# A change to a kernel

A Trainium2 kernel in raw Bass. Each change is traced through the code before it is run; then its result is given, and at the end why.

## The inputs

From the reference program:

~~~python
kernel_name = 'mk_xattn_ffn_d2_seqx_r8_f35d84'
~~~

The reference program's inputs, by name, type and shape:

~~~text
x: float32 [32, 128, 128]
ctx_1024: float32 [32, 77, 128]
L0_xattn_Wq: float32 [128, 128]
L0_xattn_bq: float32 [128]
L0_xattn_Wk: float32 [128, 128]
L0_xattn_bk: float32 [128]
L0_xattn_Wv: float32 [128, 128]
L0_xattn_bv: float32 [128]
L0_xattn_Wo: float32 [128, 128]
L0_xattn_bo: float32 [128]
L0_ffn_Wg: float32 [128, 16]
L0_ffn_w1: float32 [16, 128, 512]
L0_ffn_w2: float32 [16, 512, 128]
L1_ffn_W_up: float32 [512, 128]
L1_ffn_W_down: float32 [128, 512]
L1_ffn_W_q: float32 [512, 128]
L1_ffn_keys: float32 [4, 64, 2, 64]
L1_ffn_down_embed: float32 [512, 128]
L1_ffn_up_embed: float32 [512, 128]
~~~

## The kernel

This version passes the check below. Parts that the changes do not touch are left out, as marked.

~~~python
from contextlib import ExitStack
import numpy as np
import concourse.bass as bass
from concourse import mybir
F32 = mybir.dt.float32
BF16 = mybir.dt.bfloat16
U32 = mybir.dt.uint32
ALU = mybir.AluOpType
ACT = mybir.ActivationFunctionType
AXX = mybir.AxisListType.X
P = 128
D = 128
NT = 32
BT = 4
NB = NT // BT
NI = NB // 2
TK = 77
HEADS_A = 16
DH = D // HEADS_A
KJ = TK // HEADS_A
KA = KJ * HEADS_A
NE = 16
CAP = NT * P // NE
F = 512
FC = F // P
NBUF = 4
HP = 4
NK = 64
TOP = 8
PE_N = 512
XI = PE_N // NK
LATE = 4
SUMS = TOP + (TOP - 1) * LATE
DENSE = XI * NK
WIDE = DENSE + SUMS
HD = 1
EPS = 1e-5
MASKED = -1e30
DUMP = NT * P
class Steps:
    def __init__(self, eng, sem):
        self.eng, self.sem, self.n = eng, sem, 0
    def turn(self):
        self.eng.sem_clear(self.sem)
        self.n = 0
    def mark(self, ins):
        ins.then_inc(self.sem, 1)
        self.n += 1
        return self.n
    def need(self, n):
        self.eng.wait_ge(self.sem, n)
    def __call__(self, ins):
        self.need(self.mark(ins))
def program(nc, a):
    with ExitStack() as ctx:
        def sb(name, shape, dt=F32):
            return ctx.enter_context(nc.sbuf_tensor(f"{name}_sb", shape, dt))
        def sem(name):
            return ctx.enter_context(nc.semaphore(name))
        bank = [ctx.enter_context(nc.psum_tensor(f"bank{n}", [P, 512], F32)) for n in range(8)]
        two = range(2)
# ... lines 62 to 66 left out
        before = sb("before", [P, P], BF16)
# ... lines 68 to 152 left out
        tail = [sb(f"tail{p}", [P, 1]) for p in two]
        w_t = [sb(f"w_t{p}", [P, FC, P]) for p in two]
        wts_a, wts_d, wts_z, ctx_in = sem("wts_a"), sem("wts_d"), sem("wts_z"), sem("ctx_in")
        held = sem("held")
        consts, pool_steps, dve_steps = sem("consts"), sem("pool_steps"), sem("dve_steps")
# ... lines 158 to 160 left out
        (stat_ready, rstd_ready, xn_ready, xnt_mm, xnt_ready, kv_mm, km_ready, vm_ready, g_mm, g_ready, u_mm, u_ready,
         sc_mm, shift_ready, exp_ready, attn_ready, at_mm, at_ready, o_mm, x1_ready, xh_ready, xht_mm, xht_ready,
         lg_mm, lshift_ready, lexp_ready, oh_ready, carry_ready, loc_mm, loc_read, rows_ready) = map(sem, (
            "stat_ready rstd_ready xn_ready xnt_mm xnt_ready kv_mm km_ready vm_ready g_mm g_ready u_mm u_ready "
            "sc_mm shift_ready exp_ready attn_ready at_mm at_ready o_mm x1_ready xh_ready xht_mm xht_ready "
            "lg_mm lshift_ready lexp_ready oh_ready carry_ready loc_mm loc_read rows_ready").split())
        xh_free = sem("xh_free")
        scattered = [sem(f"scattered{p}") for p in two]
        w_in = [sem(f"w_in{b}") for b in range(NBUF)]
        xe_in = [sem(f"xe_in{b}") for b in range(NBUF)]
        xet_mm, xet_ready, h_mm, h_lo, h_hi, y_mm, y_ready = map(sem, "xet_mm xet_ready h_mm h_lo h_hi y_mm y_ready".split())
        y_out = [sem(f"y_out{p}") for p in two]
        made_row_ready = sem("made_row_ready")
        gathered = [sem(f"gathered{p}") for p in two]
        (x2_ready, cstat_ready, crstd_ready, cxn_ready, cxnt_mm, cxnt_ready, csc_mm, cmax_ready, cexp_ready, cpt_mm,
         cpt_ready, co_mm, x3_ready) = map(sem, (
            "x2_ready cstat_ready crstd_ready cxn_ready cxnt_mm cxnt_ready csc_mm cmax_ready cexp_ready cpt_mm "
            "cpt_ready co_mm x3_ready").split())
        (down_mm, xt3_mm, xt3_ready, cxh_ready, sim_mm, sim_ready, score_mm, score_ready, up_mm, h1_ready, near_ready, vv_ready,
         best_ready, bexp_ready, pp_ready, masked_ready, weigh_dve, weigh_pool, silu_ready, tail_ready, wt_mm, wt_ready,
         out_mm, x4_ready) = map(sem, (
            "down_mm xt3_mm xt3_ready cxh_ready sim_mm sim_ready score_mm score_ready up_mm h1_ready near_ready vv_ready "
            "best_ready bexp_ready pp_ready masked_ready weigh_dve weigh_pool silu_ready tail_ready wt_mm wt_ready "
            "out_mm x4_ready").split())
        xt_in = [sem(f"xt_in{p}") for p in two]
        stored = [sem(f"stored{p}") for p in two]
        block = ctx.enter_context(nc.Block())
        def load_expert(eng, e, b):
            eng.dma_start(w1[b][:, :], a["w1"][bass.ds(e, 1), :, :].rearrange("o m f -> m (o f)")).then_inc(w_in[b], 16)
            eng.dma_start(w2[b][:, :, :], a["w2"][bass.ds(e, 1), :, :].rearrange("o (c f) m -> f (o c) m", c=FC)
                          ).then_inc(w_in[b], 16)
        x_rows = a["x"].rearrange("b t d -> t b d")
        out_rows = a["out"].rearrange("b t d -> t b d")
        def begin(eng, sems, by=1):
            for s in sems:
                eng.sem_inc(s, by)
        def hold(eng, s, value):
            eng.wait_ge(s, value)
            eng.sem_inc(held, 1)
        @block.sync
        def _(sp):
            begin(sp, (*x_in, *xe_in, *y_out, *xt_in), 16)
            for t, name in ((wk_t, "wk_t"), (wv_t, "wv_t"), (wq, "wq"), (wo_t, "wo_t")):
                sp.dma_start(t[:, :], a[name]).then_inc(wts_a, 16)
            with sp.Fori(0, NI) as i:
                for p in two:
                    sp.wait_ge(x_in[p], 16 + 32 * i)
                    sp.dma_start(x_all[:, bass.ds(i * 2 * BT + p * BT, BT), :],
                                 x_rows[:, bass.ds(i * 2 * BT + p * BT, BT), :]).then_inc(x_in[p], 16)
                    sp.dma_start(ctx_t[:, bass.ds(i * 2 * BT + p * BT, BT), :],
                                 a["ctx_t"][:, bass.ds(i * 2 * BT + p * BT, BT), :]).then_inc(x_in[p], 16)
            for p in two:
                sp.wait_ge(scattered[p], 16 * BT * NI)
            def experts(i, more):
                for b in range(NBUF):
                    sp.wait_ge(xe_in[b], 16 + 16 * i)
                    sp.wait_ge(xet_mm, 1 + NBUF * i)
                    sp.dma_start(xe[b][:, :, :],
                                 a["slots"][bass.ds(i * NBUF * CAP + b * CAP, CAP), :].rearrange("(s p) d -> p s d", p=P)
                                 ).then_inc(xe_in[b], 16)
                for b in range(NBUF):
                    sp.wait_ge(y_ready, 1 + NBUF * i + b + 1)
                    sp.dma_start(a["made"][bass.ds(i * NBUF * CAP + b * CAP, CAP), :].rearrange("(s p) d -> p s d", p=P),
                                 ye[b % 2][:, :, :]).then_inc(y_out[b % 2], 16)
                    if more:
                        load_expert(sp, i * NBUF + NBUF + b, b)
            with sp.Fori(0, NE // NBUF - 1) as i:
                experts(i, True)
            experts(NE // NBUF - 1, False)
            def load_d(i):
                for p in two:
                    sp.wait_ge(up_mm, 1 + 2 * i)
                    sp.wait_ge(xt_in[p], 16 + 16 * i)
                    sp.dma_start(xt[p][:, :], x3_t[:, bass.ds(i * 2 + p, 1), :].rearrange("d o t -> d (o t)")
                                 ).then_inc(xt_in[p], 16)
            def store_d(i):
                for p in two:
                    sp.wait_ge(x4_ready, 1 + 2 * i + p + 1)
                    sp.dma_start(out_rows[:, bass.ds(i * 2 + p, 1), :],
                                 x_all[:, bass.ds(i * 2 + p, 1), :]).then_inc(stored[p], 16)
            sp.wait_ge(xt3_ready, 1 + NB)
            load_d(0)
            load_d(1)
            with sp.Fori(2, NT // 2) as i:
                load_d(i)
                store_d(i - 2)
            store_d(NT // 2 - 2)
            store_d(NT // 2 - 1)
            for p in two:
                sp.wait_ge(stored[p], 16 * (NT // 2))
        @block.gpsimd
        def _(pool):
            begin(pool, (xh_free,))
            step = Steps(pool, pool_steps)
            step(pool.memset(ident[:, :], 0.0))
# ... lines 256 to 277 left out
            step(pool.iota(iota_e[:, :], [[1, NE]], 0, 0, True))
            step(pool.iota(dump_row[:, :], [[P, NT]], DUMP, 1, True))
            step(pool.memset(carry[:, :], 0.0))
            pool.nop().then_inc(consts, 1)
            pool.wait_ge(zeroed, 64)
            def root(ready, dst, src, done):
                pool.wait_ge(*ready)
                pool.tensor_tensor(dst, src, minus_half[:, 0:BT], ALU.pow).then_inc(done, 1)
            with pool.Fori(0, NI) as i:
# ... lines 287 to 290 left out
                for p in two:
                    hold(pool, rows_ready, 2 * i + p + 1)
                    for t in range(BT):
                        pool.indirect_dma_start(out=a["slots"], out_offset=bass.IndirectOffsetOnAxis(
                            ap=scatter_row[p][:, t:t + 1], axis=0), in_=xh[p][:, t, :], in_offset=None
                        ).then_inc(scattered[p], 16)
                for p in two:
# ... lines 298 to 301 left out
            def gathers(i):
                for p in two:
                    pool.wait_ge(x2_ready, 1 + 2 * i)
                    pool.tensor_copy(made_row[p][:, :], gather_row[:, bass.ds(i * 2 * BT + p * BT, BT)]).then_inc(made_row_ready, 1)
                    hold(pool, made_row_ready, 2 * i + p + 1)
                    for t in range(BT):
                        pool.indirect_dma_start(out=yg[p][:, t, :], out_offset=None, in_=a["made"],
                                                in_offset=bass.IndirectOffsetOnAxis(
                            ap=made_row[p][:, t:t + 1], axis=0)
                        ).then_inc(gathered[p], 16)
            def roots_c(i, after):
                for q in two:
                    root((cstat_ready, 4 * i + after + q + 1),
                         rstd[q][:, :],
                         (ve3 if after else ve)[q][:, :], crstd_ready)
# ... lines 317 to 323 left out
            def sums(i):
                for p in two:
                    pool.wait_ge(near_ready, 2 * i + p + 1)
                    pool.tensor_tensor(vv[p][:, :, 0:DENSE].rearrange("p h (i j) -> p h i j", i=XI),
                                       near[p][:, :, 2 * TOP:3 * TOP].unsqueeze(3).broadcast_to([P, HP, XI, NK]),
                                       sim_y[p][:, :, :].unsqueeze(2).broadcast_to([P, HP, XI, NK]),
                                       ALU.add).then_inc(vv_ready, 1)
            def weigh_p(j):
                for p in two:
                    pool.wait_ge(score_ready, 1 + 2 * j + p + 1)
                    pool.wait_ge(masked_ready, 2 * j + p + 1)
                    pool.tensor_tensor(pp[p][:, HD:HP, :], pp[p][:, HD:HP, :],
                                       score[p][:, :].unsqueeze(1).broadcast_to([P, HP - HD, WIDE]),
                                       ALU.mult).then_inc(weigh_pool, 1)
            sums(0)
            with pool.Fori(1, NT // 2) as i:
                weigh_p(i - 1)
                sums(i)
            weigh_p(NT // 2 - 1)
        @block.scalar
        def _(act):
            begin(act, (xht_ready, at_ready, xet_ready, cpt_ready, wt_ready, score_ready, h1_ready, xt3_ready))
            for t, src in ((bq[:, :], a["bq"].rearrange("(e o) -> e o", o=1)), (bk[:, :], a["bk"].rearrange("(e o) -> e o", o=1)),
                           (bv[:, :], a["bv"].rearrange("(e o) -> e o", o=1)), (wg[:, :], a["wg"]),
                           (bo_rows[:, :], a["bo"].rearrange("(o e) -> o e", o=1).broadcast_to([KA, D]))):
                act.dma_start(t, src).then_inc(wts_a, 16)
            act.dma_start(wq1[:, :, :], a["w_q"].rearrange("(c q) d -> q c d", q=P)).then_inc(wts_z, 16)
            act.dma_start(keys1[:, :, :], a["keys"]).then_inc(wts_z, 16)
            for b in range(NBUF):
                load_expert(act, b, b)
            act.dma_start(ctx_nat[:, :, :], a["ctx"].rearrange("b k d -> k b d")).then_inc(ctx_in, 16)
            for t, src in ((w_up_t[:, :], a["w_up_t"]), (w_down_t[:, :, :], a["w_down_t"].rearrange("(c i) d -> i c d", c=FC)),
                           (down_t[:, :], a["down_t"]), (up_e[:, :, :], a["up_e"].rearrange("(c i) d -> i c d", c=FC))):
                act.dma_start(t, src).then_inc(wts_d, 16)
            def copy(done, dst, src):
                act.activation(dst, src, ACT.Copy).then_inc(done, 1)
            with act.Fori(0, NI) as i:
                def each(ready, work, k=1):
                    for p in two:
                        act.wait_ge(ready, 2 * i + p + 1)
                        work(p)
                each(xnt_mm, lambda p: copy(xnt_ready, xn_t[p][:, :, :], bank[4 * p + 2][:, :].rearrange("p (b t) -> p b t", b=BT)))
                def g_out(p):
                    act.activation(gk[p][:, :, :], bank[4 * p + 1][:, 0:BT * KA].rearrange("p (b k) -> p b k", b=BT), ACT.Copy)
                    copy(g_ready, ck[p][:, :, :], bank[4 * p + 1][0:1, BT * KA:2 * BT * KA].rearrange("p (b k) -> p b k", b=BT))
                each(g_mm, g_out)
                each(shift_ready, lambda p: act.activation(attn[p][:, :, :], attn[p][:, :, :], ACT.Exp, scale=DH ** -0.5
                                                           ).then_inc(exp_ready, 1))
                each(at_mm, lambda p: copy(at_ready, attn_t[p][:, :, :], bank[4 * p + 3][0:KA, :].rearrange("p (b t) -> p b t", b=BT)))
                each(xht_mm, lambda p: copy(xht_ready, xn_t[p][:, :, :], bank[4 * p + 2][:, :].rearrange("p (b t) -> p b t", b=BT)))
                each(lshift_ready, lambda p: act.activation(lexp[p][:, :, :], lexp[p][:, :, :], ACT.Exp).then_inc(lexp_ready, 1))
            with act.Fori(0, NE // NBUF) as i:
                def slots_out(b):
                    act.wait_ge(h_mm, 1 + NBUF * i + max(b - 1, 0))
                    act.wait_ge(xet_mm, 1 + NBUF * i + b + 1)
                    copy(xet_ready, xe_t[b % 2][:, :], bank[b % 2][:, 0:CAP])
                def relu_lo(b):
                    act.wait_ge(y_mm, 1 + NBUF * i + max(b - 1, 0))
                    act.wait_ge(h_mm, 1 + NBUF * i + b + 1)
                    act.activation(he[b % 2][:, 0:2, :], bank[2 + 2 * (b % 2)][:, :].rearrange("p (c s) -> p c s", c=2),
                                   ACT.Relu).then_inc(h_lo, 1)
# ... lines 385 to 390 left out
            with act.Fori(0, NI) as i:
                def each(ready, work):
                    for p in two:
                        act.wait_ge(ready, 2 * i + p + 1)
                        work(p)
                each(cxnt_mm, lambda p: copy(cxnt_ready, xn_t[p][:, :, :], bank[4 * p][:, :].rearrange("p (b t) -> p b t", b=BT)))
                def exps(p):
                    for t in range(BT):
                        ins = act.activation(sc[p][:, t, :], sc[p][:, t, :], ACT.Exp, bias=cmax[p][:, t:t + 1],
                                             accum_out=csum[p][:, t:t + 1])
                    ins.then_inc(cexp_ready, 1)
                each(cmax_ready, exps)
                each(cpt_mm, lambda p: copy(cpt_ready, p_t[p][:, :, :], bank[4 * p + 2][0:TK, :].rearrange("p (b t) -> p b t", b=BT)))
                each(xt3_mm, lambda p: copy(xt3_ready, x3_t[:, bass.ds(i * 2 * BT + p * BT, BT), :],
                                            bank[4 * p][:, :].rearrange("p (b t) -> p b t", b=BT)))
            def front(i):
                for p in two:
                    act.wait_ge(sim_mm, 2 * i + p + 1)
                    both = bank[4 * p + 1][:, :].rearrange("p (s h k) -> p s h k", s=2, h=HP)
                    act.activation(sim_x[p][:, :, 2 * TOP:], both[:, 0], ACT.Copy)
                    copy(sim_ready, sim_y[p][:, :, :], both[:, 1])
                for p in two:
                    act.wait_ge(up_mm, 1 + 2 * i + p + 1)
                    act.wait_ge(down_mm, 1 + 2 * i)
                    act.activation(h1[p][:, :, :], bank[4 * p][:, :].rearrange("p (c t) -> p c t", c=FC), ACT.Silu
                                   ).then_inc(h1_ready, 1)
            def silus(j, p):
                act.wait_ge(weigh_dve, 2 * j + p + 1)
                act.activation(pp[p][:, 0:HD, :], pp[p][:, 0:HD, :], ACT.Silu)
                act.wait_ge(weigh_pool, 2 * j + p + 1)
                for h in range(HD, HP):
                    ins = act.activation(pp[p][:, h, :], pp[p][:, h, :], ACT.Silu, scale=bsum[p][:, h:h + 1])
                ins.then_inc(silu_ready, 1)
            def score_out(i, p):
                act.wait_ge(score_mm, 2 * i + p + 1)
                act.activation(score[p][:, 0:PE_N], bank[4 * p + 2][:, :], ACT.Copy)
                copy(score_ready, score[p][:, PE_N:WIDE], bank[4 * p + 2][:, PE_N - 1:PE_N].broadcast_to([P, SUMS]))
            def weights_out(j, p):
                act.wait_ge(wt_mm, 2 * j + p + 1)
                copy(wt_ready, w_t[p][:, :, :], bank[4 * p + 1][:, :].rearrange("p (c t) -> p c t", c=FC))
            def exps(i, p):
                act.wait_ge(best_ready, 2 * i + p + 1)
                act.activation(bexp[p][:, :, :], best[p][:, :, :], ACT.Exp).then_inc(bexp_ready, 1)
                act.wait_ge(vv_ready, 2 * i + p + 1)
                act.activation(pp[p][:, :, :], vv[p][:, :, :], ACT.Exp).then_inc(pp_ready, 1)
            def turn(i, j):
                if i is not None:
                    front(i)
                for p in two:
                    if j is not None:
                        silus(j, p)
                    if i is not None:
                        score_out(i, p)
                for p in two:
                    if j is not None:
                        weights_out(j, p)
                    if i is not None:
                        exps(i, p)
            turn(0, None)
            with act.Fori(1, NT // 2) as i:
                turn(i, i - 1)
            turn(None, NT // 2 - 1)
        @block.tensor
        def _(pe):
            begin(pe, (xet_mm, h_mm, y_mm, up_mm, down_mm))
            pe.wait_ge(consts, 1)
            pe.wait_ge(wts_z, 32)
            for s in two:
                for h in range(HP):
                    c, lo = s * 2 + h // 2, (h % 2) * NK
                    ins = pe.matmul(bank[6 + h % 2][:, c * NK:(c + 1) * NK], wq1[lo:lo + NK, c, :],
                                    keys1[lo:lo + NK, c, :], start=True, stop=True, skip_group_check=True)
                    ins.then_inc(z_mm, 1)
            pe.wait_ge(z_ready, 2)
            pe.wait_ge(wts_a, 16 * 9)
            pe.wait_ge(consts, 2)
            with pe.Fori(0, NI) as i:
                def turn(p):
                    return 2 * i + p + 1
                for p in two:
                    pe.wait_ge(x_in[p], 16 + 32 * i + 32)
                    pe.wait_ge(loc_read, 1 + 2 * i)
                    kv = bank[4 * p][:, :].rearrange("p (v b k) -> p v b k", v=2, b=BT)
                    pe.matmul(kv[:, 0], wk_t[:, :], ctx_t[:, bass.ds(i * 2 * BT + p * BT, BT), 0:KA], start=True, stop=True)
                    pe.matmul(kv[:, 1], wv_t[:, :], ctx_t[:, bass.ds(i * 2 * BT + p * BT, BT), 0:KA], start=True, stop=True).then_inc(kv_mm, 1)
                for p in two:
                    pe.wait_ge(xn_ready, turn(p))
                    pe.wait_ge(xht_ready, 1 + 2 * i)
                    for t in range(BT):
                        ins = pe.transpose(bank[4 * p + 2][:, t * P:(t + 1) * P], xn[p][:, t, :], ident[:, :])
                    ins.then_inc(xnt_mm, 1)
                for p in two:
                    pe.wait_ge(km_ready, turn(p))
                    pe.wait_ge(x1_ready, 1 + 2 * i)
                    kf = km[p][:, :, :].rearrange("p b k -> p (b k)")
                    pe.matmul(bank[4 * p + 1][:, 0:BT * KA], wq[:, :], kf, start=True, stop=True)
                    pe.matmul(bank[4 * p + 1][0:1, BT * KA:2 * BT * KA], bq[:, :], kf, start=True, stop=True).then_inc(g_mm, 1)
                for p in two:
                    pe.wait_ge(vm_ready, turn(p))
                    pe.wait_ge(at_ready, 1 + 2 * i)
                    for t in range(BT):
                        ins = pe.matmul(bank[4 * p + 3][0:KA, t * D:(t + 1) * D], vm[p][:, t, :], wo_t[:, :], start=True, stop=True)
# ... lines 493 to 508 left out
                for p in two:
                    pe.wait_ge(at_ready, 1 + turn(p))
                    for t in range(BT):
                        ins = pe.matmul(bank[4 * p + 1][:, t * D:(t + 1) * D], attn_t[p][:, t, :], uv[p][:, t, :], start=True, stop=True)
# ... lines 513 to 518 left out
                for p in two:
                    pe.wait_ge(xht_ready, 1 + turn(p))
                    for t in range(BT):
                        ins = pe.matmul(bank[4 * p][:, t * NE:(t + 1) * NE], xn_t[p][:, t, :], wg[:, :], start=True, stop=True)
                    ins.then_inc(lg_mm, 1)
                for p in two:
# ... lines 525 to 527 left out
                    for t in range(BT - 1):
                        left = BT - 1 - t
                        pe.matmul(o[:, (t + 1) * NE:].rearrange("p (b e) -> p b e", b=left), ones_bf[:, :],
                                  onehot[p][:, t:t + 1, :].broadcast_to([P, left, NE]), start=False, stop=False)
                    pe.wait_ge(carry_ready, 1 + 2 * i + p)
                    pe.matmul(o.rearrange("p (b e) -> p b e", b=BT), ones_bf[:, :],
                              carry[:, :].unsqueeze(1).broadcast_to([P, BT, NE]), start=False, stop=True).then_inc(loc_mm, 1)
            pe.wait_ge(loc_read, 1 + NB)
            with pe.Fori(0, NE // NBUF) as i:
                def slots_t(b):
                    pe.wait_ge(xe_in[b], 16 + 16 * i + 16)
                    pe.wait_ge(xet_ready, 1 + NBUF * i + max(b - 1, 0))
                    for s in two:
                        ins = pe.transpose(bank[b % 2][:, s * P:(s + 1) * P], xe[b][:, s, :], ident[:, :])
                    ins.then_inc(xet_mm, 1)
                def hidden(b):
                    pe.wait_ge(w_in[b], 32 * i + 32)
                    pe.wait_ge(xet_ready, 1 + NBUF * i + b + 1)
                    for c in range(FC):
                        ins = pe.matmul(bank[2 + 2 * (b % 2) + c // 2][:, (c % 2) * CAP:(c % 2 + 1) * CAP],
                                        w1[b][:, c * P:(c + 1) * P], xe_t[b % 2][:, :], start=True, stop=True)
                    ins.then_inc(h_mm, 1)
                def make(b):
                    pe.wait_ge(h_lo, NBUF * i + b + 1)
                    pe.wait_ge(h_hi, NBUF * i + b + 1)
                    pe.wait_ge(y_ready, 1 + NBUF * i + max(b - 1, 0))
                    for s in two:
                        for c in range(FC):
                            ins = pe.matmul(bank[6 + b % 2][:, s * D:(s + 1) * D], he[b % 2][:, c, s * P:(s + 1) * P],
                                            w2[b][:, c, :], start=c == 0, stop=c == FC - 1)
                    ins.then_inc(y_mm, 1)
                slots_t(0)
                slots_t(1)
                hidden(0)
                hidden(1)
                for b in range(2, NBUF):
                    slots_t(b)
                    make(b - 2)
                    hidden(b)
                make(NBUF - 2)
                make(NBUF - 1)
            pe.wait_ge(y_ready, 1 + NE)
            pe.wait_ge(ctx_in, 16)
            with pe.Fori(0, NI) as i:
                def turn(p):
                    return 2 * i + p + 1
                for p in two:
                    pe.wait_ge(cxn_ready, turn(p))
                    pe.wait_ge(xt3_ready, 1 + 2 * i)
                    for t in range(BT):
                        ins = pe.transpose(bank[4 * p][:, t * P:(t + 1) * P], xn[p][:, t, :], ident[:, :])
# ... lines 579 to 589 left out
                        ins = pe.transpose(bank[4 * p + 2][0:TK, t * P:(t + 1) * P], sc[p][:, t, :], ident[:, :])
                    ins.then_inc(cpt_mm, 1)
                for p in two:
                    pe.wait_ge(cpt_ready, 1 + turn(p))
                    pe.wait_ge(x3_ready, 1 + 2 * i)
                    for t in range(BT):
                        ins = pe.matmul(bank[4 * p + 3][:, t * D:(t + 1) * D], p_t[p][:, t, :],
                                        ctx_nat[:, bass.ds(i * 2 * BT + p * BT + t, 1), :].rearrange("k o d -> k (o d)"),
                                        start=True, stop=True)
                    ins.then_inc(co_mm, 1)
                for p in two:
                    pe.wait_ge(cxh_ready, turn(p))
                    for t in range(BT):
                        ins = pe.transpose(bank[4 * p][:, t * P:(t + 1) * P], xh[p][:, t, :], ident[:, :])
                    ins.then_inc(xt3_mm, 1)
            pe.wait_ge(xt3_ready, 1 + NB)
            pe.wait_ge(x3_ready, 1 + NB)
            pe.wait_ge(wts_d, 64)
            def front(i):
                for p in two:
                    pe.wait_ge(xt_in[p], 32 + 16 * i)
                    pe.wait_ge(wt_ready, 1 + 2 * i - 2 * (i is not FIRST))
                    pe.matmul(bank[4 * p + 1][:, :], xt[p][:, :], z1[:, :], start=True, stop=True).then_inc(sim_mm, 1)
                for p in two:
                    pe.wait_ge(score_ready, 1 + 2 * i)
                    pe.matmul(bank[4 * p + 2][:, :], xt[p][:, :], down_t[:, :], start=True, stop=True).then_inc(score_mm, 1)
                for p in two:
                    pe.wait_ge(h1_ready, 1 + 2 * i)
                    for c in range(FC):
                        ins = pe.matmul(bank[4 * p][:, c * P:(c + 1) * P], w_up_t[:, c * P:(c + 1) * P], xt[p][:, :],
                                        start=True, stop=True)
                    ins.then_inc(up_mm, 1)
            def down(j):
                for p in two:
                    pe.wait_ge(h1_ready, 1 + 2 * j + p + 1)
                    pe.wait_ge(x4_ready, 1 + 2 * j)
                    for c in range(FC):
                        ins = pe.matmul(bank[4 * p + 3][:, 0:D], h1[p][:, c, :], w_down_t[:, c, :], start=c == 0, stop=False)
                    ins.then_inc(down_mm, 1)
            def back(i, j):
                for p in two:
                    if i is not None:
                        pe.wait_ge(sim_ready, 2 * i + p + 1)
                    pe.wait_ge(tail_ready, 2 * j + p + 1)
                    for c in range(FC):
                        for h in range(HP):
                            ins = pe.matmul(bank[4 * p + 1][:, c * P:(c + 1) * P], pp[p][:, h, c * P:(c + 1) * P], ident[:, :],
                                            is_transpose=True, start=h == 0, stop=h == HP - 1)
                    ins.then_inc(wt_mm, 1)
                for p in two:
                    pe.wait_ge(wt_ready, 1 + 2 * j + p + 1)
                    for c in range(FC):
                        ins = pe.matmul(bank[4 * p + 3][:, 0:D], w_t[p][:, c, :], up_e[:, c, :], start=False, stop=c == FC - 1)
                    ins.then_inc(out_mm, 1)
            FIRST = 0
            front(FIRST)
            with pe.Fori(1, NT // 2) as i:
                down(i - 1)
                front(i)
                back(i, i - 1)
            down(NT // 2 - 1)
            back(None, NT // 2 - 1)
        @block.vector
        def _(dve):
            begin(dve, (loc_read, x1_ready, carry_ready, y_ready, x3_ready, x4_ready, x2_ready))
            step = Steps(dve, dve_steps)
            def blk(i, p):
                return bass.ds(i * 2 * BT + p * BT, BT)
            def tile(i, p, t):
                return bass.ds(i * 2 * BT + p * BT + t, 1)
            def x_tile(i, p, t):
                return x_all[:, tile(i, p, t), :].rearrange("p o d -> p (o d)")
            def statistics(i, p, done, ve):
                for t in range(BT):
                    ins = dve.bn_stats(bn[p][:, t, :], x_tile(i, p, t))
                step(ins)
                for t in range(BT):
                    ins = dve.bn_aggr(mv[p][:, t, :], bn[p][:, t, :])
                step(ins)
                dve.tensor_scalar(ve[p][:, :], mv[p][:, :, 1], EPS, None, ALU.add).then_inc(done, 1)
            def normalise(i, p, dst, done):
                for t in range(BT):
                    ins = dve.tensor_scalar(dst[:, t, :], x_tile(i, p, t), mv[p][:, t, 0:1], rstd[p][:, t:t + 1],
                                            ALU.subtract, ALU.mult)
                ins.then_inc(done, 1)
# ... lines 675 to 680 left out
            with dve.Fori(0, NI) as i:
                step.turn()
                def turn(p):
                    return 2 * i + p + 1
# ... lines 685 to 717 left out
                for p in two:
                    dve.wait_ge(o_mm, turn(p))
                    dve.tensor_tensor(x_all[:, blk(i, p), :], x_all[:, blk(i, p), :],
                                      bank[4 * p + 1][:, :].rearrange("p (b d) -> p b d", b=BT), ALU.add).then_inc(x1_ready, 1)
                    hold(dve, x1_ready, 1 + turn(p))
                    statistics(i, p, stat_ready, ve)
                for p in two:
# ... lines 725 to 741 left out
                for p in two:
                    dve.wait_ge(oh_ready, turn(p))
                    dve.wait_ge(loc_mm, turn(p))
                    step(dve.tensor_reduce(ohsum[:, :], onehot[p][:, :, :].rearrange("p b e -> p e b"), AXX, ALU.add))
                    dve.tensor_tensor(carry[:, :], carry[:, :], ohsum[:, :], ALU.add).then_inc(carry_ready, 1)
                    dve.wait_ge(carry_ready, 1 + turn(p))
                    dve.tensor_tensor(place[p][:, :, :], onehot[p][:, :, :],
                                      bank[4 * p][:, 256:256 + BT * NE].rearrange("p (b e) -> p b e", b=BT),
                                      ALU.mult).then_inc(loc_read, 1)
                    dve.wait_ge(loc_read, 1 + turn(p))
                    step(dve.tensor_reduce(loc[p][:, :], place[p][:, :, :], AXX, ALU.add))
                    step(dve.tensor_scalar(valid[p][:, :], loc[p][:, :], float(CAP), None, ALU.is_lt))
                    step(dve.tensor_scalar(loc[p][:, :], loc[p][:, :], float(CAP - 1), None, ALU.min))
                    step(dve.scalar_tensor_tensor(out=slot[p][:, :], in0=eidx[p][:, :], scalar=float(CAP), in1=loc[p][:, :],
                                                  op0=ALU.mult, op1=ALU.add))
# ... lines 757 to 765 left out
            with dve.Fori(0, NE // NBUF) as i:
                def relu_hi(b):
                    dve.wait_ge(y_mm, 1 + NBUF * i + max(b - 1, 0))
                    dve.wait_ge(h_mm, 1 + NBUF * i + b + 1)
                    dve.tensor_scalar(he[b % 2][:, 2:4, :], bank[3 + 2 * (b % 2)][:, :].rearrange("p (c s) -> p c s", c=2),
                                      0.0, None, ALU.max).then_inc(h_hi, 1)
                def rows_out(b):
                    dve.wait_ge(y_mm, 1 + NBUF * i + b + 1)
                    dve.wait_ge(y_out[b % 2], 16 + 32 * i + 16 * (b // 2))
                    dve.tensor_copy(ye[b % 2][:, :, :], bank[6 + b % 2][:, 0:CAP].rearrange("p (s d) -> p s d", s=2)
                                    ).then_inc(y_ready, 1)
                relu_hi(0)
                relu_hi(1)
# ... lines 779 to 783 left out
            with dve.Fori(0, NI) as i:
                step.turn()
                def turn(p):
                    return 2 * i + p + 1
                for p in two:
                    dve.wait_ge(gathered[p], 16 * BT * i + 16 * BT)
                    for t in range(BT):
                        ins = dve.scalar_tensor_tensor(out=x_tile(i, p, t), in0=yg[p][:, t, :], scalar=gate[:, tile(i, p, t)],
                                                       in1=x_tile(i, p, t), op0=ALU.mult, op1=ALU.add)
                    ins.then_inc(x2_ready, 1)
                    hold(dve, x2_ready, 1 + turn(p))
                    statistics(i, p, cstat_ready, ve)
                for p in two:
# ... lines 797 to 806 left out
                    dve.wait_ge(cexp_ready, turn(p))
                    step(dve.reciprocal(csum[p][:, :], csum[p][:, :]))
                for p in two:
                    dve.wait_ge(co_mm, turn(p))
                    for t in range(BT):
                        ins = dve.scalar_tensor_tensor(out=x_tile(i, p, t), in0=bank[4 * p + 3][:, t * D:(t + 1) * D],
                                                       scalar=csum[p][:, t:t + 1], in1=x_tile(i, p, t), op0=ALU.mult, op1=ALU.add)
                    ins.then_inc(x3_ready, 1)
                    hold(dve, x3_ready, 1 + turn(p))
                    statistics(i, p, cstat_ready, ve3)
                for p in two:
                    dve.wait_ge(crstd_ready, 4 * i + 2 + p + 1)
                    normalise(i, p, xh[p], cxh_ready)
            def masks(j):
                for p in two:
                    dve.wait_ge(bexp_ready, 2 * j + p + 1)
                    step(dve.tensor_reduce(bsum[p][:, :], bexp[p][:, :, :], AXX, ALU.add))
                    summed = step.mark(dve.reciprocal(bsum[p][:, :], bsum[p][:, :]))
                for p in two:
                    dve.wait_ge(pp_ready, 2 * j + p + 1)
                    for h in range(HP):
                        ins = dve.scalar_tensor_tensor(out=pp[p][:, h, :], in0=vv[p][:, h, :], scalar=best[p][:, h, TOP - 1:TOP],
                                                       in1=pp[p][:, h, :], op0=ALU.is_ge, op1=ALU.mult)
                    ins.then_inc(masked_ready, 1)
                step.need(summed)
                for p in two:
                    dve.wait_ge(masked_ready, 2 * j + p + 1)
                    dve.wait_ge(score_ready, 1 + 2 * j + p + 1)
                    for h in range(HD):
                        ins = dve.scalar_tensor_tensor(out=pp[p][:, h, :], in0=pp[p][:, h, :], scalar=bsum[p][:, h:h + 1],
                                                       in1=score[p][:, :], op0=ALU.mult, op1=ALU.mult)
                    ins.then_inc(weigh_dve, 1)
            def tails(j, p):
                dve.wait_ge(silu_ready, 2 * j + p + 1)
                step(dve.tensor_reduce(tail[p][:, :], pp[p][:, :, DENSE:WIDE], mybir.AxisListType.XY, ALU.add))
                dve.tensor_tensor(pp[p][:, 0, PE_N - 1:PE_N], pp[p][:, 0, PE_N - 1:PE_N], tail[p][:, :], ALU.add
                                  ).then_inc(tail_ready, 1)
            def tops(i, p):
                hold(dve, sim_ready, 2 * i + p + 1)
                for h in range(HP):
                    ins = dve.max(sim_x[p][:, h, TOP:2 * TOP], sim_x[p][:, h, 2 * TOP + XI:])
                others = step.mark(ins)
                for h in range(HP):
                    ins = dve.max(top_y[p][:, h, :], sim_y[p][:, h, :])
                step.need(others)
                for h in range(HP):
                    ins = dve.max(sim_x[p][:, h, 0:TOP], sim_x[p][:, h, TOP:2 * TOP + XI])
                step(ins)
                step(dve.tensor_tensor(most[p][:, :], sim_x[p][:, :, 0], top_y[p][:, :, 0], ALU.add))
                near_n = dve.tensor_tensor(near[p][:, :, :], sim_x[p][:, :, 0:3 * TOP],
                                           most[p][:, :].unsqueeze(2).broadcast_to([P, HP, 3 * TOP]), ALU.subtract)
                near_n.then_inc(near_ready, 1)
                dve.wait_ge(near_ready, 2 * i + p + 1)
                for dst, at in ((pair[p][:, :, :], 0), (vv[p][:, :, DENSE:WIDE], TOP)):
                    dve.tensor_tensor(dst[:, :, 0:TOP], near[p][:, :, at:at + 1].broadcast_to([P, HP, TOP]), top_y[p][:, :, :], ALU.add)
                    ins = dve.tensor_tensor(dst[:, :, TOP:SUMS].rearrange("p h (r c) -> p h r c", c=LATE),
                                            near[p][:, :, at + 1:at + TOP].unsqueeze(3).broadcast_to([P, HP, TOP - 1, LATE]),
                                            top_y[p][:, :, 0:LATE].unsqueeze(2).broadcast_to([P, HP, TOP - 1, LATE]), ALU.add)
                step(ins)
                for h in range(HP):
                    ins = dve.max(best[p][:, h, :], pair[p][:, h, :])
                ins.then_inc(best_ready, 1)
            def turn(i, j):
                step.turn()
                if j is not None:
                    masks(j)
                for p in two:
                    if i is not None:
                        tops(i, p)
                    if j is not None:
                        tails(j, p)
                if j is not None:
                    for p in two:
                        dve.wait_ge(out_mm, 2 * j + p + 1)
                        xs = x_all[:, bass.ds(2 * j + p, 1), :].rearrange("p o d -> p (o d)")
                        dve.tensor_tensor(xs, xs, bank[4 * p + 3][:, 0:D], ALU.add).then_inc(x4_ready, 1)
            turn(0, None)
            with dve.Fori(1, NT // 2) as i:
                turn(i, i - 1)
            turn(None, NT // 2 - 1)
def kernel(**inputs):
    from concourse import bacc
    from concourse.bass_utils import run_bass_kernel_spmd
    i = {name: np.asarray(value) for name, value in inputs.items()}
    keys = i["L1_ffn_keys"].transpose(2, 0, 3, 1)
    keys = keys.reshape(2, HP // 2, 2 * NK, NK).reshape(HP, P, NK).transpose(1, 0, 2)
    arrays = {
        "x": i["x"], "ctx": i["ctx_1024"], "ctx_t": i["ctx_1024"].transpose(2, 0, 1),
        "wq": i["L0_xattn_Wq"], "wk_t": i["L0_xattn_Wk"].T, "wv_t": i["L0_xattn_Wv"].T, "wo_t": i["L0_xattn_Wo"].T,
        "bq": i["L0_xattn_bq"], "bk": i["L0_xattn_bk"], "bv": i["L0_xattn_bv"], "bo": i["L0_xattn_bo"],
        "wg": i["L0_ffn_Wg"], "w1": i["L0_ffn_w1"], "w2": i["L0_ffn_w2"],
        "w_up_t": i["L1_ffn_W_up"].T, "w_down_t": i["L1_ffn_W_down"].T, "w_q": i["L1_ffn_W_q"], "keys": keys,
# ... lines 899 to 902 left out
    args = {name: nc.dram_tensor(name, value.shape, F32, kind="ExternalInput").ap() for name, value in arrays.items()}
    args["out"] = nc.dram_tensor("out", (NT, P, D), F32, kind="ExternalOutput").ap()
    args["slots"] = nc.dram_tensor("slots", (DUMP + NT * P, D), F32, kind="Internal").ap()
    args["made"] = nc.dram_tensor("made", (NE * CAP, D), F32, kind="Internal").ap()
# ... lines 907 to 909 left out
~~~

## The check

Each version is built for the chip and then run in the instruction-level simulator with its race detector on. The run must end, and the outputs must be finite and agree with the reference within bounds. A version can fail by a data race, a semaphore race, a deadlock, NaN or inf, wrong values, a read of memory that it has not written, or a refusal by the build. The simulator fills memory that was never written with NaN and refuses most reads of bytes that still belong to an earlier tile.

## Change 1, to the kernel above

~~~diff
--- before.py
+++ after.py
@@ -342,7 +342,7 @@
             weigh_p(NT // 2 - 1)
         @block.scalar
         def _(act):
-            begin(act, (xht_ready, at_ready, xet_ready, cpt_ready, wt_ready, score_ready, h1_ready, xt3_ready))
+            begin(act, (xht_ready, at_ready, xet_ready, cpt_ready, score_ready, h1_ready, xt3_ready))
             for t, src in ((bq[:, :], a["bq"].rearrange("(e o) -> e o", o=1)), (bk[:, :], a["bk"].rearrange("(e o) -> e o", o=1)),
                            (bv[:, :], a["bv"].rearrange("(e o) -> e o", o=1)), (wg[:, :], a["wg"]),
                            (bo_rows[:, :], a["bo"].rearrange("(o e) -> o e", o=1).broadcast_to([KA, D]))):
@@ -409,6 +409,7 @@
                     both = bank[4 * p + 1][:, :].rearrange("p (s h k) -> p s h k", s=2, h=HP)
                     act.activation(sim_x[p][:, :, 2 * TOP:], both[:, 0], ACT.Copy)
                     copy(sim_ready, sim_y[p][:, :, :], both[:, 1])
+            def hidden(i):
                 for p in two:
                     act.wait_ge(up_mm, 1 + 2 * i + p + 1)
                     act.wait_ge(down_mm, 1 + 2 * i)
@@ -425,9 +426,6 @@
                 act.wait_ge(score_mm, 2 * i + p + 1)
                 act.activation(score[p][:, 0:PE_N], bank[4 * p + 2][:, :], ACT.Copy)
                 copy(score_ready, score[p][:, PE_N:WIDE], bank[4 * p + 2][:, PE_N - 1:PE_N].broadcast_to([P, SUMS]))
-            def weights_out(j, p):
-                act.wait_ge(wt_mm, 2 * j + p + 1)
-                copy(wt_ready, w_t[p][:, :, :], bank[4 * p + 1][:, :].rearrange("p (c t) -> p c t", c=FC))
             def exps(i, p):
                 act.wait_ge(best_ready, 2 * i + p + 1)
                 act.activation(bexp[p][:, :, :], best[p][:, :, :], ACT.Exp).then_inc(bexp_ready, 1)
@@ -441,10 +439,9 @@
                         silus(j, p)
                     if i is not None:
                         score_out(i, p)
-                for p in two:
-                    if j is not None:
-                        weights_out(j, p)
-                    if i is not None:
+                if i is not None:
+                    hidden(i)
+                    for p in two:
                         exps(i, p)
             turn(0, None)
             with act.Fori(1, NT // 2) as i:
@@ -605,14 +602,17 @@
             pe.wait_ge(xt3_ready, 1 + NB)
             pe.wait_ge(x3_ready, 1 + NB)
             pe.wait_ge(wts_d, 64)
-            def front(i):
+            def keys_and_scores(i):
                 for p in two:
                     pe.wait_ge(xt_in[p], 32 + 16 * i)
-                    pe.wait_ge(wt_ready, 1 + 2 * i - 2 * (i is not FIRST))
+                    if i is not FIRST:
+                        pe.wait_ge(sim_ready, 2 * i)
+                        pe.wait_ge(wt_ready, 2 * i - 1)
                     pe.matmul(bank[4 * p + 1][:, :], xt[p][:, :], z1[:, :], start=True, stop=True).then_inc(sim_mm, 1)
                 for p in two:
                     pe.wait_ge(score_ready, 1 + 2 * i)
                     pe.matmul(bank[4 * p + 2][:, :], xt[p][:, :], down_t[:, :], start=True, stop=True).then_inc(score_mm, 1)
+            def up(i):
                 for p in two:
                     pe.wait_ge(h1_ready, 1 + 2 * i)
                     for c in range(FC):
@@ -626,10 +626,8 @@
                     for c in range(FC):
                         ins = pe.matmul(bank[4 * p + 3][:, 0:D], h1[p][:, c, :], w_down_t[:, c, :], start=c == 0, stop=False)
                     ins.then_inc(down_mm, 1)
-            def back(i, j):
-                for p in two:
-                    if i is not None:
-                        pe.wait_ge(sim_ready, 2 * i + p + 1)
+            def back(j):
+                for p in two:
                     pe.wait_ge(tail_ready, 2 * j + p + 1)
                     for c in range(FC):
                         for h in range(HP):
@@ -642,16 +640,18 @@
                         ins = pe.matmul(bank[4 * p + 3][:, 0:D], w_t[p][:, c, :], up_e[:, c, :], start=False, stop=c == FC - 1)
                     ins.then_inc(out_mm, 1)
             FIRST = 0
-            front(FIRST)
+            keys_and_scores(FIRST)
+            up(FIRST)
             with pe.Fori(1, NT // 2) as i:
+                keys_and_scores(i)
                 down(i - 1)
-                front(i)
-                back(i, i - 1)
+                up(i)
+                back(i - 1)
             down(NT // 2 - 1)
-            back(None, NT // 2 - 1)
+            back(NT // 2 - 1)
         @block.vector
         def _(dve):
-            begin(dve, (loc_read, x1_ready, carry_ready, y_ready, x3_ready, x4_ready, x2_ready))
+            begin(dve, (wt_ready, loc_read, x1_ready, carry_ready, y_ready, x3_ready, x4_ready, x2_ready))
             step = Steps(dve, dve_steps)
             def blk(i, p):
                 return bass.ds(i * 2 * BT + p * BT, BT)
@@ -822,14 +822,12 @@
                     dve.wait_ge(bexp_ready, 2 * j + p + 1)
                     step(dve.tensor_reduce(bsum[p][:, :], bexp[p][:, :, :], AXX, ALU.add))
                     summed = step.mark(dve.reciprocal(bsum[p][:, :], bsum[p][:, :]))
-                for p in two:
                     dve.wait_ge(pp_ready, 2 * j + p + 1)
                     for h in range(HP):
                         ins = dve.scalar_tensor_tensor(out=pp[p][:, h, :], in0=vv[p][:, h, :], scalar=best[p][:, h, TOP - 1:TOP],
                                                        in1=pp[p][:, h, :], op0=ALU.is_ge, op1=ALU.mult)
                     ins.then_inc(masked_ready, 1)
-                step.need(summed)
-                for p in two:
+                    step.need(summed)
                     dve.wait_ge(masked_ready, 2 * j + p + 1)
                     dve.wait_ge(score_ready, 1 + 2 * j + p + 1)
                     for h in range(HD):
@@ -841,6 +839,9 @@
                 step(dve.tensor_reduce(tail[p][:, :], pp[p][:, :, DENSE:WIDE], mybir.AxisListType.XY, ALU.add))
                 dve.tensor_tensor(pp[p][:, 0, PE_N - 1:PE_N], pp[p][:, 0, PE_N - 1:PE_N], tail[p][:, :], ALU.add
                                   ).then_inc(tail_ready, 1)
+            def weights_out(j, p):
+                dve.wait_ge(wt_mm, 2 * j + p + 1)
+                dve.tensor_copy(w_t[p][:, :, :], bank[4 * p + 1][:, :].rearrange("p (c t) -> p c t", c=FC)).then_inc(wt_ready, 1)
             def tops(i, p):
                 hold(dve, sim_ready, 2 * i + p + 1)
                 for h in range(HP):
@@ -876,6 +877,8 @@
                     if j is not None:
                         tails(j, p)
                 if j is not None:
+                    for p in two:
+                        weights_out(j, p)
                     for p in two:
                         dve.wait_ge(out_mm, 2 * j + p + 1)
                         xs = x_all[:, bass.ds(2 * j + p, 1), :].rearrange("p o d -> p (o d)")
~~~

### Trace

1. The hunks in order.
 - ACT `begin` drops `wt_ready`.
 - ACT `front` splits: `sim_x`/`sim_y` copies stay, and the `h1` Silu becomes `hidden(i)` (bank `4*p`, `up_mm`, `down_mm`, `h1_ready`).
 - ACT `weights_out` is removed (bank `4*p+1`, `w_t`, `wt_mm`, `wt_ready`).
 - ACT `turn` now runs `hidden(i)` and both `exps(i, p)` after the silus and scores.
 - PE `front` splits into `keys_and_scores` and `up`; the former waits `sim_ready >= 2*i` and `wt_ready >= 2*i - 1`, except in the first call.
 - PE `back(j)` loses `pe.wait_ge(sim_ready, 2 * i + p + 1)`.
 - The PE loop order becomes keys, down, up, back.
 - DVE `begin` gains `wt_ready`.
 - DVE `masks` merges its loops, with `step.need(summed)` inside.
 - DVE gains `weights_out`, called for both p before the `x4` adds.

2. Does `wt_ready` still count correctly? DVE seeds it to 1 and adds 2 per `weights_out` pair, so after j it is 3+2j. PE trip i=1 waits 1, the seed; no weights exist yet. Trip 2 waits 3, which is after `weights_out(0)`. Trip 15 waits 29, after `weights_out(13)`. In `back(j)` the wait `1 + 2 * j + p + 1` gives 2 and 3 for j=0, and 32 and 33 after the loop for j=15, with 33 the final total. All incrementing is on one engine. The counts agree.

3. Can the key matmul overwrite bank `4*p+1` too early? Trip 1 waits `sim_ready >= 2`, both ACT copies of tile pair 0. Trip 2 waits 4 and `wt_ready >= 3`, so the DVE reads of transposed weights 0 are complete too. Trip 15 waits 30 and 29. For the unguarded first call, `pe.wait_ge(x3_ready, 1 + NB)` stands before it and follows the attention work. The earlier uses of this bank in that phase are partly left out, but their results feed the probabilities that reach `co_mm` and then `x3_ready`.

4. Does `back(i-1)` overwrite sim(i) in bank `4*p+1` without its removed wait? It waits `tail_ready >= 2*j+p+1`. On DVE, `tails(j, p)` follows `tops(i, p)`, which begins with `hold(dve, sim_ready, 2 * i + p + 1)`. For i=1, p=0: sim_ready 3, then tail_ready 1, then the transpose. For p=1: sim_ready 4, then tail_ready 2. The removed wait is implied by that chain. After the loop, the last `back(15)` has tail_ready 31 and 32, and no sim(16) exists.

5. Is the circular wait on the new order closed? In trip 1, PE runs keys(1) on `sim_ready` 2, scores on `score_ready` 3 from ACT turn 0, and down(0) on `h1_ready` 2 and 3 from `hidden(0)`. Then up(1) needs `h1_ready` 3, already met. Back(0) needs tails on DVE, which need the ACT silus; those precede `hidden(1)`. ACT `hidden(1)` needs `up_mm` 4 and 5 and `down_mm` 3, all available before back(0). DVE `weights_out` needs `wt_mm`, then PE needs `wt_ready`, then DVE needs `out_mm`. Nothing loops. Turn 0 also runs: `hidden(0)` gets `up_mm` 2 and 3, and `down_mm` 1 is the seed.

6. Is `w_t[p]` safe on DVE? `weights_out(j+1, p)` comes after the same DVE queue waited `out_mm >= 2*j + p + 1`. An fp32 PSUM read and SBUF write by VectorE is legal.

7. Is `masks` safe merged? For p=0 the sum is stepped, the reciprocal is marked as `summed`, and `step.need(summed)` precedes the read of `bsum[0]`. For p=1 the new mark is needed likewise. For j=0 in turn 1, `pp_ready` is waited at 1 and 2; ACT supplied both in turn 0. ACT also scales by `bsum` in `silus`, after `weigh_dve`, which follows the need. This closes.

8. What left with ACT `weights_out`? Its line `act.wait_ge(wt_mm, 2 * j + p + 1)` stood before `exps(i, p)` on ACT. `exps` writes
 `act.activation(pp[p][:, :, :], vv[p][:, :, :], ACT.Exp)`.
 The reader behind `wt_mm` is the PE transpose of `pp[p][:, h, c * P:(c + 1) * P]` in `back(j)`. Does another wait keep exp(i) off pp(j)?

9. Turn (1, 0), p=0. ACT has finished its silus of pp[0] and signals `silu_ready` 1. It then does score_out(1,0), silus(0,1) and score_out(1,1). `hidden(1)` waits `up_mm` 4 and 5 and `down_mm` 3; on PE, up(1) and down(0) both precede back(0), so neither proves any transpose of pp. Next comes `act.wait_ge(best_ready, 2 * i + p + 1)` with value 3, incremented at the end of `tops(1, 0)`. On DVE, `tails(0, 0)` follows that `tops`, so 3 does not cover it. Then `vv_ready` 3 comes from Pool `sums(1)`, which waits only `near_ready` 3 after `weigh_p(0)`; `near_ready` is also signalled before the tails. So ACT may write all of pp[0] while these are pending:
 - DVE `tensor_reduce(tail[p]..., pp[p][:, :, DENSE:WIDE]...)` and the add at column `PE_N - 1`;
 - sixteen PE transposes of pp[0], behind `tail_ready` 1.

10. Could the data path order them indirectly? ACT would have to observe `tail_ready`, `wt_mm`, `wt_ready`, `out_mm` or `x4_ready`, or something issued after them. For p=0, `best_ready` 4 is waited only in `exps(1, 1)`, after the write of pp[0]. For p=1, `best_ready` 4 precedes `tails(0, 1)`, and again no wait sees its reads. `down_mm` 3 depends on `x4_ready` 1, the seed. In trip 8 the same waits give `down_mm` 17, `up_mm` 18 and 19, and `best_ready` 17 and 18; none covers tile pair 7's transposes. Trip 15 is alike.

11. Are there two copies of pp by parity of i? The allocation is in left-out lines, but i and j both index `pp[p]` with p in (0, 1), and `silus(j, p)`, `tails(j, p)` and `exps(i, p)` all name the same buffer. The bytes are shared.

12. Other moved reads. For `sim_x`, ACT front(i) still follows `best_ready` and `vv_ready` of i-1 in `exps(i-1)`. `h1[p]` is overwritten after `down_mm >= 1 + 2*i`. `xt[p]` is reloaded after `up_mm >= 1 + 2*i`; the key and score reads precede up on PE, whose matmuls complete in program order. `score[p]` is overwritten after the silus waits on weigh_dve and weigh_pool of j. `bexp[p]` is rewritten in exps(i); its reader masks(j) precedes `tops(i, p)` and `best_ready`. These hold.

13. Weighing. Unordered accesses arise in every loop trip, among them ACT's Exp into `pp[p]` against DVE's tail read and write and PE's transposes of the previous pair. The race detector should report this in trip 1, before wrong values could be compared at the end. No deadlock, semaphore-count fault or build refusal precedes it. The forecast is a data race on pp.

Verdict before the run: it fails with a data race (chance of passing: 4 in 100).

### Result

The version failed with a data race.

~~~text
RaceCondition: Single-core race (core 0)
WRITE(arena_sb) without proper synchronization with prior op READ(arena_sb) which is DVE instruction #899, but this WRITE is only synchronized with DVE instructions through #898.
Prior Instruction I-2259 : DVE TensorReduce wait:S[silu_ready]>=R[DVE_tmp_2193] out=[dt.float32@tail0_sb_set:[[1, 128], [1, 1]]] in=[dt.float32@arena_sb_set+4896:[[8768, 128], [548, 4], [1, 36]]] op=AluOpType.add axis=AxisListType.XY  update:S[dve_steps]++1
Current Instruction I-845 : ACT Activation wait:S[vv_ready]>=R[Activation_tmp_798] out=[dt.float32@arena_sb_set+4384:[[8768, 128], [1, 2192]]] in=[dt.float32@arena_sb_set:[[8768, 128], [1, 2192]], 0, 1, 0] func=ActivationFunctionType.Exp  update:S[pp_ready]++1
~~~

## Trying a fix

Steps 8 to 10 found it: I-845 is the `pp` Exp in `exps`, behind `vv_ready`; DVE #899 (I-2259) is the `tails` reduction, covered only through #898. ACT must wait for `wt_mm`, which covers both the tails and the transposes; `tail_ready` would leave the latter open.

~~~diff
--- before.py
+++ after.py
@@ -443,4 +443,6 @@
                     hidden(i)
                     for p in two:
+                        if j is not None:
+                            act.wait_ge(wt_mm, 2 * j + p + 1)
                         exps(i, p)
             turn(0, None)
~~~

In trip 1 ACT waits for `wt_mm` 1 and 2, after back(0)'s transposes, which follow `tail_ready` 1 and 2 and hence the reductions. Those tails need `silu_ready`, given earlier in the same ACT turn, and `sim_ready` from `front(1)`; PE reaches back(0) without `hidden(1)`. So no circular wait appears. DVE keeps its own wait on the same increments. The remaining risk is another race among the moved reads, hidden by the first. Chance of passing: 91 in 100.

The patched version passed the check.

The run confirms that the race is gone and that no other was reported; the patched version was not run on a chip. The patch cures the fault and keeps the copy on DVE. For the `pp` Exp, the order it restores is the one that the kernel before the change had. The wait also holds the `bexp` Exp, which does not touch `pp`; placed just before the `pp` Exp, it would leave that one free, though that placement was not run.

## Why change 1 failed

The deciding rule, from the code, is that a semaphore covers only what precedes its increment. Before the change, `weights_out(j, p)` on ACT waited `wt_mm` just ahead of `exps(i, p)`, and that wait protected the tails and the transposes alike. The Trainium skill's architecture page says engines run in parallel and unsynchronised access to the same memory is a real hazard, so a chip is exposed too; no chip run is shown.

The trace in hindsight. The forecast was right. Steps 8 to 10 decided it: the wait that left with `weights_out`, then `best_ready` 3 raised before `tails(0, 0)`. The message confirms the DVE half. The conflict with the sixteen PE transposes follows from the code but is not named by the message. Step 3's account of earlier uses of bank `4*p+1` rested partly on left-out lines. The patched version's pass shows that the check found no second fault in the reordered PE loop, the merged `masks` or the moved `wt_ready`, though no run tested these hunks alone.

To carry over. When a copy moves to another engine, list the waits that leave the old queue and check which later accesses there relied on them. For a reused buffer, check that for each earlier reader or writer on another engine some wait that remains before the new write counts an increment ordered after that engine's last access.
